# A change to a kernel

A Trainium2 kernel in Tile for eight cores. Each change is traced through the code before it is run; then its result is given, and at the end why.

## The inputs

From the reference program:

~~~python
kernel_name = 'mk_sandwich_d1_jaxref_r4_3895c6'
_drawn_inputs = setup_float32
def setup_float32(seed: int=0):
    np.random.seed(seed)
    _w = jnp.asarray
    def _L0_attn_setup():
        import jax, jax.numpy as jnp
        import numpy as np
        import math
        B, S, D = (4, 512, 256)
        H = 16
        HD = D // H
        DL = 64
        LAMBDA_DECAY = 0.01
        key = jax.random.key(0)
        ks = jax.random.split(key, 8)
        sc = lambda fan_in: 1.0 / math.sqrt(fan_in)
        return {'x': jax.random.normal(ks[0], (B, S, D), dtype=jnp.float32), 'W_q': jax.random.normal(ks[1], (D, D), dtype=jnp.float32) * sc(D), 'W_k': jax.random.normal(ks[2], (D, D), dtype=jnp.float32) * sc(D), 'W_v': jax.random.normal(ks[3], (D, D), dtype=jnp.float32) * sc(D), 'W_o': jax.random.normal(ks[4], (D, D), dtype=jnp.float32) * sc(D), 'W_down_kv': jax.random.normal(ks[5], (D, DL), dtype=jnp.float32) * sc(D), 'W_up_k': jax.random.normal(ks[6], (DL, D), dtype=jnp.float32) * sc(DL), 'W_up_v': jax.random.normal(ks[7], (DL, D), dtype=jnp.float32) * sc(DL)}
    _L0_attn_in = _L0_attn_setup()
    def _L0_ffn_setup():
        import jax, jax.numpy as jnp
        import numpy as np
        HIDDEN = 256
        N_ROUTED = 16
        N_SHARED = 2
        TOP_K = 2
        MID_R = HIDDEN // 4
        MID_S = HIDDEN // 2
        key = jax.random.key(0)
        ks = jax.random.split(key, 8)
        s = 0.02
        return {'x': jax.random.normal(ks[0], (2, 256, HIDDEN), dtype=jnp.float32), 'router_w': jax.random.normal(ks[1], (HIDDEN, N_ROUTED), dtype=jnp.float32) * s, 'wg_r': jax.random.normal(ks[2], (N_ROUTED, HIDDEN, MID_R), dtype=jnp.float32) * s, 'wu_r': jax.random.normal(ks[3], (N_ROUTED, HIDDEN, MID_R), dtype=jnp.float32) * s, 'wd_r': jax.random.normal(ks[4], (N_ROUTED, MID_R, HIDDEN), dtype=jnp.float32) * s, 'wg_s': jax.random.normal(ks[5], (N_SHARED, HIDDEN, MID_S), dtype=jnp.float32) * s, 'wu_s': jax.random.normal(ks[6], (N_SHARED, HIDDEN, MID_S), dtype=jnp.float32) * s, 'wd_s': jax.random.normal(ks[7], (N_SHARED, MID_S, HIDDEN), dtype=jnp.float32) * s}
    _L0_ffn_in = _L0_ffn_setup()
    _d = {'L0_attn_x': _L0_attn_in['x'], 'L0_attn_W_q': _L0_attn_in['W_q'], 'L0_attn_W_k': _L0_attn_in['W_k'], 'L0_attn_W_v': _L0_attn_in['W_v'], 'L0_attn_W_o': _L0_attn_in['W_o'], 'L0_attn_W_down_kv': _L0_attn_in['W_down_kv'], 'L0_attn_W_up_k': _L0_attn_in['W_up_k'], 'L0_attn_W_up_v': _L0_attn_in['W_up_v'], 'L0_ffn_router_w': _L0_ffn_in['router_w'], 'L0_ffn_wg_r': _L0_ffn_in['wg_r'], 'L0_ffn_wu_r': _L0_ffn_in['wu_r'], 'L0_ffn_wd_r': _L0_ffn_in['wd_r'], 'L0_ffn_wg_s': _L0_ffn_in['wg_s'], 'L0_ffn_wu_s': _L0_ffn_in['wu_s'], 'L0_ffn_wd_s': _L0_ffn_in['wd_s']}
    _x0 = _d['L0_attn_x']
    _d['L0_attn_x'] = jax.random.normal(jax.random.fold_in(jax.random.key(0), 1), (2, 2048, 256), dtype=_x0.dtype)
    del _x0
    return _d
def setup_float32(seed=0):
    import zlib
    import numpy as np
    out = dict(_drawn_inputs(seed))
    spreads = {}
    factors = {}
    for name, (base, spread) in spreads.items():
        noise = np.random.default_rng([zlib.crc32(name.encode()), seed]).standard_normal(out[name].shape)
        drawn = base * np.exp(spread * noise) if base else spread * noise
        out[name] = jnp.asarray(drawn.astype(out[name].dtype))
    for name, factor in factors.items():
        out[name] = (out[name] * factor).astype(out[name].dtype)
    return out
def setup_inputs():
    return {k: jnp.asarray(v).astype(jnp.bfloat16) for k, v in setup_float32(0).items()}
~~~

## The kernel

This version passes the check below.

~~~python
import math
from contextlib import ExitStack
import ml_dtypes
import numpy as np
import concourse.bass as bass
from concourse import mybir
F32 = mybir.dt.float32
BF = mybir.dt.bfloat16
U32 = mybir.dt.uint32
ALU = mybir.AluOpType
ACTF = mybir.ActivationFunctionType
AX = mybir.AxisListType
LAM = 0.01
EPS = 1e-5
def input_shard_spec():
    return {"L0_attn_x": ("core_a", None, None)}
def _tables():
    t = np.zeros((4, 128, 12), np.float32)
    lq = math.log(1.0 / 16.0)
    for c in range(4):
        for p in range(128):
            before = p % 32 < 16
            row = [-LAM, lq] if before else [LAM, -LAM * 511 + lq]
            row += [LAM, -LAM * 511] if before else [-LAM, 0.0]
            row += [math.exp(LAM * 511) if before else 0.0, 0.0 if before else math.exp(LAM * 511)]
            for r in (1, 2, 3):
                if c + r < 4:
                    row.append(0.0 if before else math.exp(-LAM * (512 * r - 511)))
                else:
                    row.append(math.exp(-LAM * (512 * (4 - r) - 511)) if before else 0.0)
            t[c, p, : len(row)] = row
    return t
def kernel(tc, ins, outs):
    nc = tc.nc
    np_bf = ml_dtypes.bfloat16
    x = ins["L0_attn_x"]
    out = outs[0]
    tab_d = nc.inline_tensor(_tables(), name="facs")
    ident_d = nc.inline_tensor(np.eye(128).astype(np_bf), name="ident_bf")
    identf_d = nc.inline_tensor(np.eye(128).astype(np.float32), name="ident_f32")
    jj, ii = np.meshgrid(np.arange(128), np.arange(128), indexing="ij")
    dm_d = nc.inline_tensor(np.exp(-2 * LAM * np.maximum(jj - ii, 0)).astype(np.float32), name="dmat")
    sel = np.zeros((16, 8, 128), np.float32)
    for m in range(8):
        sel[2 * m, m, :64] = 1
        sel[2 * m + 1, m, 64:] = 1
    sel_d = nc.inline_tensor(sel.reshape(16, 1024).astype(np_bf), name="selmat")
    with ExitStack() as es:
        wp = es.enter_context(tc.sbuf_pool(name="wp", bufs=1))
        sb = es.enter_context(tc.sbuf_pool(name="sb", bufs=2))
        pp = es.enter_context(tc.sbuf_pool(name="pp", bufs=4))
        pa = es.enter_context(tc.psum_pool(name="pa", bufs=1))
        def W(shape, dt, name):
            return wp.tile(shape, dt, name=name)
        xs = [W([128, 4, 256], BF, f"x{r}") for r in range(4)]
        pid = nc.sync.partition_id()
        def load_x(r):
            nc.sync.dma_start(
                out=xs[r][:],
                in_=x[0, bass.ds(((pid + r) % 4) * 512, 512), :].rearrange("(a p) d -> p a d", p=128),
            )
        wk = W([128, 2, 256], BF, "wk")
        wv = W([128, 2, 256], BF, "wv")
        wq = W([128, 2, 256], BF, "wq")
        wd = W([128, 2, 64], BF, "wd")
        wuk = W([64, 256], BF, "wuk")
        wuv = W([64, 256], BF, "wuv")
        ident = W([128, 128], BF, "ident")
        identf = W([128, 128], F32, "identf")
        tab = W([128, 12], F32, "tab")
        dm = W([128, 1, 128], F32, "dm")
        load_x(0)
        nc.scalar.dma_start(out=wk[:], in_=ins["L0_attn_W_k"][:, :].rearrange("(k p) d -> p k d", p=128))
        nc.scalar.dma_start(out=wv[:], in_=ins["L0_attn_W_v"][:, :].rearrange("(k p) d -> p k d", p=128))
        nc.scalar.dma_start(out=ident[:], in_=ident_d[:, :])
        nc.sync.dma_start(
            out=tab[:], in_=tab_d[bass.ds(pid % 4, 1), :, :].rearrange("a p f -> p (a f)")
        )
        nc.scalar.dma_start(out=wd[:], in_=ins["L0_attn_W_down_kv"][:, :].rearrange("(k p) d -> p k d", p=128))
        nc.scalar.dma_start(out=wq[:], in_=ins["L0_attn_W_q"][:, :].rearrange("(k p) d -> p k d", p=128))
        nc.sync.dma_start(out=wuk[:], in_=ins["L0_attn_W_up_k"][:, :])
        nc.sync.dma_start(out=wuv[:], in_=ins["L0_attn_W_up_v"][:, :])
        load_x(1)
        nc.sync.dma_start(out=dm[:, 0, :], in_=dm_d[:, :])
        load_x(2)
        load_x(3)
        wo = W([128, 2, 256], BF, "wo")
        rw = W([128, 2, 16], BF, "rw")
        wg = W([128, 2, 1280], BF, "wg")
        wu = W([128, 2, 1280], BF, "wu")
        wdn = W([128, 10, 256], BF, "wdn")
        selt = W([16, 1024], BF, "selt")
        nc.sync.dma_start(out=identf[:], in_=identf_d[:, :])
        nc.sync.dma_start(out=wo[:], in_=ins["L0_attn_W_o"][:, :].rearrange("(k p) n -> p k n", p=128))
        nc.sync.dma_start(out=rw[:], in_=ins["L0_ffn_router_w"][:, :].rearrange("(k p) e -> p k e", p=128))
        for dst, r_, s_ in ((wg, "L0_ffn_wg_r", "L0_ffn_wg_s"), (wu, "L0_ffn_wu_r", "L0_ffn_wu_s")):
            for k in range(2):
                nc.sync.dma_start(
                    out=dst[:, k, 0:1024].rearrange("p (e m) -> p e m", m=64),
                    in_=ins[r_][:, k * 128 : (k + 1) * 128, :].rearrange("e p m -> p e m"),
                )
                nc.sync.dma_start(
                    out=dst[:, k, 1024:1280].rearrange("p (e m) -> p e m", m=128),
                    in_=ins[s_][:, k * 128 : (k + 1) * 128, :].rearrange("e p m -> p e m"),
                )
        nc.sync.dma_start(
            out=wdn[:, 0:8, :],
            in_=ins["L0_ffn_wd_r"][:, :, :].rearrange("e m d -> (e m) d").rearrange("(t p) d -> p t d", p=128),
        )
        nc.sync.dma_start(out=wdn[:, 8:10, :], in_=ins["L0_ffn_wd_s"][:, :, :].rearrange("n p d -> p n d"))
        nc.sync.dma_start(out=selt[:], in_=sel_d[:, :])
        es.enter_context(
            tc.manual_schedule(
                engines={
                    mybir.EngineType.PE,
                    mybir.EngineType.Activation,
                    mybir.EngineType.DVE,
                    mybir.EngineType.Pool,
                }
            )
        )
        mhalf = W([128, 4], F32, "mhalf")
        nc.vector.memset(mhalf[:], -0.5)
        warm = W([128, 4], F32, "warm")
        io512 = W([128, 512], F32, "io512")
        nc.gpsimd.iota(io512[:], pattern=[[1, 512]], base=0, channel_multiplier=0, allow_small_or_imprecise_dtypes=True)
        io16 = io512[:, 0:16]
        facq = W([128, 512], F32, "facq")
        fack = W([128, 512], F32, "fack")
        vs = W([128, 16, 16, 32], BF, "vs")
        qs = W([128, 4, 512], BF, "qs")
        kp = W([128, 4, 512], BF, "kp")
        km = W([128, 4, 512], BF, "km")
        ko = W([128, 4, 3, 512], BF, "ko")
        def banks(pool):
            def get(dt=F32):
                return pool.tile([128, 512 if dt == F32 else 1024], dt, name="w", tag="w")[:]
            return get
        def dup(ap):
            p = ap.shape[0]
            n = ap.shape[1] // 16
            return ap.rearrange("p (h d) -> p h d", d=16).unsqueeze(2).to_broadcast([p, n, 2, 16])
        def stats(blocks, name):
            n = len(blocks)
            st = sb.tile([128, n, 6], F32, name=name + "st", tag=f"st{n}", bufs=4)
            mv = sb.tile([128, n, 2], F32, name=name + "mv", tag=f"mv{n}", bufs=8)
            for i in range(n):
                nc.vector.bn_stats(st[:, i, :], blocks[i])
            for i in range(n):
                nc.vector.bn_aggr(mv[:, i, :], st[:, i, :])
            ve = sb.tile([128, n], F32, name=name + "ve", tag=f"ve{n}", bufs=4)
            nc.vector.tensor_scalar(ve[:], mv[:, :, 1], EPS, None, op0=ALU.add)
            rs = sb.tile([128, n], F32, name=name + "rs", tag=f"rs{n}", bufs=8)
            nc.gpsimd.tensor_tensor(rs[:], ve[:], mhalf[:, 0:n], op=ALU.pow)
            return mv, rs
        xns = [W([128, 4, 256], BF, f"xn{r}") for r in range(4)]
        xnT = [W([128, 2, 512], BF, f"xnT{r}") for r in range(4)]
        xst = {}
        def x_stats(r, half):
            xst[r, half] = stats([xs[r][:, 2 * half + i, :] for i in range(2)], "x")
        def x_norm(r, a, eng):
            mv, rs = xst[r, a // 2]
            i = a % 2
            eng.tensor_scalar(
                xns[r][:, a, :], xs[r][:, a, :], mv[:, i, 0:1], rs[:, i : i + 1], op0=ALU.subtract, op1=ALU.mult
            )
        def x_trans(r, half, bk, copy):
            p = bk(BF)
            for k in range(2):
                for i in range(2):
                    a = 2 * half + i
                    nc.tensor.transpose(
                        p[:, k * 256 + i * 128 : k * 256 + i * 128 + 128], xns[r][:, a, k * 128 : (k + 1) * 128], ident[:]
                    )
            copy(
                xnT[r][:, :, half * 256 : half * 256 + 256],
                p[:, 0:512].rearrange("p (k n) -> p k n", k=2),
            )
        wck = W([128, 2, 512], BF, "wck")
        wcv = W([128, 2, 256], BF, "wcv")
        wqd = W([128, 2, 512], BF, "wqd")
        def proj(p, w, r, g, c0, c1):
            for k in range(2):
                nc.tensor.matmul(
                    p[:, 0 : c1 - c0],
                    lhsT=w[:, k, g * 128 : (g + 1) * 128],
                    rhs=xnT[r][:, k, c0:c1],
                    start=k == 0,
                    stop=k == 1,
                )
        def k_out(dst, p, c0, c1, col):
            nc.vector.scalar_tensor_tensor(
                dst, p, tab[:, col : col + 1], fack[:, c0:c1], op0=ALU.mult, op1=ALU.mult
            )
        def prep_k0(g, bk):
            p = bk()
            proj(p, wck, 0, g, 0, 512)
            k_out(kp[:, g, 0:128], p[:, 0:128], 0, 128, 4)
            k_out(km[:, g, 128:512], p[:, 128:512], 128, 512, 5)
        def prep_k0_rest(g, bk):
            p = bk()
            proj(p, wck, 0, g, 128, 512)
            k_out(kp[:, g, 128:512], p[:, 0:384], 128, 512, 4)
        def prep_k(r, g, bk):
            p = bk()
            proj(p, wck, r, g, 0, 512)
            k_out(ko[:, g, r - 1, :], p, 0, 512, 5 + r)
        def prep_q(g, c0, c1, bk):
            p = bk()
            proj(p, wqd, 0, g, c0, c1)
            nc.vector.tensor_tensor(qs[:, g, c0:c1], p[:, 0 : c1 - c0], facq[:, c0:c1], op=ALU.mult)
        def prep_v(r, a2, bk, copy):
            p = bk()
            for a in (2 * a2, 2 * a2 + 1):
                for k in range(2):
                    nc.tensor.matmul(
                        p[:, (a % 2) * 256 : (a % 2) * 256 + 256],
                        lhsT=xnT[r][:, k, a * 128 : (a + 1) * 128],
                        rhs=wcv[:, k, :],
                        start=k == 0,
                        stop=k == 1,
                    )
            copy(
                vs[:, 4 * r + 2 * a2 : 4 * r + 2 * a2 + 2, :, 0:16],
                p.rearrange("p (a h d) -> p a h d", a=2, d=16),
            )
        order = []
        for a in range(4):
            if a < 3:
                order += [(a, g, r, h) for r in range(4) for g in range(4) for h in range(4)]
            else:
                order += [(a, g, r, h) for g in range(4) for r in range(4) for h in range(4)]
        tiles = []
        while order:
            n = 3 - len(tiles) % 2
            tiles.append(order[:n])
            order = order[n:]
        accs = {}
        def qk(ps, t, ti):
            n = 3 - ti % 2
            s = ps.tile([128, n, 512], F32, name="s", tag=f"s{n}")
            pt = pp.tile([128, n, 512], BF, name="p", tag=f"p{n}")
            for kk in range(4):
                for i, (a, g, r, h) in enumerate(t):
                    rows = slice(32 * h, 32 * h + 32)
                    cols = slice(kk * 128, kk * 128 + 128)
                    if r == 0:
                        kt = (kp if kk <= a else km)[rows, g, cols]
                    else:
                        kt = ko[rows, g, r - 1, cols]
                    nc.tensor.matmul(
                        s[:, i, cols], lhsT=kt, rhs=qs[rows, g, a * 128 : (a + 1) * 128], start=True, stop=True
                    )
            own = [i for i, (a, g, r, h) in enumerate(t) if r == 0]
            while own:
                n = sum(1 for i in own if t[i][0] == t[own[0]][0])
                a, i = t[own[0]][0], own[0]
                v = s[:, i : i + n, a * 128 : (a + 1) * 128]
                nc.vector.tensor_tensor(v, v, dm[:].to_broadcast([128, n, 128]), op=ALU.mult)
                own = own[n:]
            nc.scalar.activation(pt[:, 0 : len(t), :], s[:, 0 : len(t), :], ACTF.Exp)
            return pt
        def pv(t, pt):
            done = []
            for kk in range(4):
                for i, (a, g, r, h) in t:
                    if a not in accs:
                        accs[a] = pa.tile([128, 512], F32, name="acc", tag="acc")
                    nc.tensor.matmul(
                        accs[a][32 * h : 32 * h + 32, g * 128 : (g + 1) * 128],
                        lhsT=vs[:, 4 * r + kk, 4 * g + h, :],
                        rhs=pt[:, i, kk * 128 : (kk + 1) * 128],
                        start=(g, r, kk) == (0, 0, 0),
                        stop=(r, kk) == (3, 3),
                        skip_group_check=True,
                    )
            for _, (a, g, r, h) in t:
                if (r, h) == (3, 3):
                    if a == 3:
                        done.append((a, [g]))
                    elif g == 3:
                        done.append((a, [0, 1, 2, 3]))
            return done
        osb = {}
        def norm(a, gs, bk):
            if a not in osb:
                osb[a] = W([128, 256], BF, f"o_{a}")
            g0, n = gs[0], len(gs)
            u = sb.tile([128, 512], F32, name="u", tag="u")
            nc.vector.tensor_copy(u[:, 0 : n * 128], accs[a][:, g0 * 128 : (g0 + n) * 128])
            yield
            p = bk()
            for i in range(n):
                nc.tensor.transpose(p[:, i * 128 : (i + 1) * 128], u[:, i * 128 : (i + 1) * 128], identf[:])
            v = p[:, 0 : n * 128].rearrange("p (h d) -> p h d", d=32)
            rc = sb.tile([128, 16], F32, name="rc", tag="rc")
            nc.vector.reciprocal(rc[:, 0 : 4 * n], v[:, :, 16])
            nc.vector.tensor_tensor(
                osb[a][:, g0 * 64 : (g0 + n) * 64].rearrange("p (h d) -> p h d", d=16),
                v[:, :, 0:16],
                rc[:, 0 : 4 * n].unsqueeze(2).to_broadcast([128, 4 * n, 16]),
                op=ALU.mult,
            )
            yield
        def post(a, bk, tail):
            def T(shape, dt, name):
                return W(shape, dt, f"{name}_{a}")
            p = bk(BF)
            for k in range(2):
                nc.tensor.transpose(p[:, k * 128 : (k + 1) * 128], osb[a][:, k * 128 : (k + 1) * 128], ident[:])
            oT = T([128, 2, 128], BF, "oT")
            nc.vector.tensor_copy(oT[:].rearrange("p k n -> p (k n)"), p[:, 0:256])
            yield
            y = bk()[:, 0:256]
            for k in range(2):
                nc.tensor.matmul(y, lhsT=oT[:, k, :], rhs=wo[:, k, :], start=k == 0, stop=k == 1)
            mv1, rs1 = stats([y], "y")
            yield
            x1s = T([128, 256], F32, "x1s")
            nc.vector.scalar_tensor_tensor(x1s[:], y, rs1[:, 0:1], xs[0][:, a, :], op0=ALU.mult, op1=ALU.add)
            mv, rs = stats([x1s[:]], "z")
            yield
            x2 = T([128, 256], BF, "x2")
            nc.vector.tensor_scalar(x2[:], x1s[:], mv[:, 0, 0:1], rs[:, 0:1], op0=ALU.subtract, op1=ALU.mult)
            nb = T([128, 1], F32, "nb")
            nc.vector.tensor_tensor(nb[:], mv1[:, 0, 0:1], rs1[:, 0:1], op=ALU.mult)
            yield
            p = bk(BF)
            for k in range(2):
                nc.tensor.transpose(p[:, k * 128 : (k + 1) * 128], x2[:, k * 128 : (k + 1) * 128], ident[:])
            x2T = T([128, 2, 128], BF, "x2T")
            nc.vector.tensor_copy(x2T[:].rearrange("p k n -> p (k n)"), p[:, 0:256])
            yield
            def mid(w, m, cnt):
                p = bk()
                for i in range(cnt):
                    for k in range(2):
                        nc.tensor.matmul(
                            p[:, i * 128 : (i + 1) * 128],
                            lhsT=w[:, k, (m + i) * 128 : (m + i + 1) * 128],
                            rhs=x2T[:, k, :],
                            start=k == 0,
                            stop=k == 1,
                        )
                return p[:, 0 : cnt * 128]
            def gate(m, cnt):
                gp = mid(wg, m, cnt)
                w = cnt * 128
                th = sb.tile([128, 512], F32, name="th", tag="th")
                nc.scalar.activation(th[:, 0:w], gp, ACTF.Tanh, scale=0.5)
                t1 = sb.tile([128, 512], BF, name="t1", tag="t1")
                nc.vector.scalar_tensor_tensor(t1[:, 0:w], th[:, 0:w], 1.0, gp, op0=ALU.add, op1=ALU.mult)
                return t1[:, 0:w]
            hT = T([128, 10, 128], BF, "hT")
            lp = bk()[:, 0:16]
            for k in range(2):
                nc.tensor.matmul(lp, lhsT=x2T[:, k, :], rhs=rw[:, k, :], start=k == 0, stop=k == 1)
            mx = T([128, 1], F32, "mx")
            nc.vector.reduce_max(mx[:], lp, axis=AX.X)
            e = T([128, 16], F32, "e")
            nc.vector.tensor_scalar(e[:], lp, mx[:, 0:1], None, op0=ALU.subtract)
            nc.scalar.activation(e[:], e[:], ACTF.Exp)
            t1 = gate(8, 2)
            yield
            up = mid(wu, 8, 2)
            nc.vector.scalar_tensor_tensor(
                hT[:, 8:10, :].rearrange("p a n -> p (a n)"), t1, 0.5, up, op0=ALU.mult, op1=ALU.mult
            )
            top = T([128, 8], F32, "top")
            idx = T([128, 8], U32, "idx")
            sm = T([128, 1], F32, "sm")
            den = T([128, 1], F32, "den")
            idf = T([128, 2], F32, "idf")
            wt = T([128, 2], F32, "wt")
            nc.vector.max_with_indices(top[:], idx[:], e[:])
            nc.vector.reduce_sum(sm[:], e[:], axis=AX.X)
            nc.vector.reduce_sum(den[:], top[:, 0:2], axis=AX.X)
            nc.vector.tensor_copy(idf[:], idx[:, 0:2])
            if not tail:
                yield
            nc.vector.scalar_tensor_tensor(den[:], sm[:], 1e-9, den[:], op0=ALU.mult, op1=ALU.add)
            nc.vector.reciprocal(den[:], den[:])
            nc.vector.tensor_scalar(wt[:], top[:, 0:2], den[:, 0:1], 0.5, op0=ALU.mult, op1=ALU.mult)
            cb = T([128, 2, 16], BF, "cb")
            for j in range(2):
                nc.vector.tensor_scalar(
                    cb[:, j, :], io16, idf[:, j : j + 1], wt[:, j : j + 1], op0=ALU.is_equal, op1=ALU.mult
                )
            comb = T([128, 16], BF, "comb")
            nc.vector.tensor_tensor(comb[:], cb[:, 0, :], cb[:, 1, :], op=ALU.add)
            combT = T([16, 128], BF, "combT")
            yield
            for m in (0, 4):
                t1 = gate(m, 4)
                if m == 0:
                    p = bk(BF)
                    nc.tensor.transpose(p[0:16, 0:128], comb[:], ident[:])
                    nc.vector.tensor_copy(combT[:], p[0:16, 0:128])
                yield
                up = mid(wu, m, 4)
                t2 = sb.tile([128, 512], BF, name="t2", tag="t2")
                nc.vector.tensor_tensor(t2[:], t1, up, op=ALU.mult)
                yield
                cp = bk()
                for i in range(4):
                    nc.tensor.matmul(
                        cp[:, i * 128 : (i + 1) * 128],
                        lhsT=selt[:, (m + i) * 128 : (m + i + 1) * 128],
                        rhs=combT[:, :],
                        start=True,
                        stop=True,
                    )
                nc.vector.tensor_tensor(hT[:, m : m + 4, :].rearrange("p a n -> p (a n)"), t2[:], cp, op=ALU.mult)
                yield
            y = bk()[:, 0:256]
            for j, m in enumerate((8, 9, 0, 1, 2, 3, 4, 5, 6, 7)):
                nc.tensor.matmul(y, lhsT=hT[:, m, :], rhs=wdn[:, m, :], start=j == 0, stop=j == 9)
                if j == 5:
                    yield
            mv2, rs2 = stats([y], "y")
            yield
            t0 = T([128, 256], F32, "t0")
            nc.vector.scalar_tensor_tensor(t0[:], y, rs2[:, 0:1], x1s[:], op0=ALU.mult, op1=ALU.add)
            nc.vector.scalar_tensor_tensor(nb[:], mv2[:, 0, 0:1], rs2[:, 0:1], nb[:], op0=ALU.mult, op1=ALU.add)
            fin = T([128, 256], BF, "fin")
            nc.vector.tensor_scalar(fin[:], t0[:], nb[:, 0:1], None, op0=ALU.subtract)
            every = T([128, 8, 256], BF, "every")
            with tc.collective(replica_groups=[list(range(8))], shared_outs=[every[:]], sems=1) as cc:
                (recv,) = cc.sems
                cc.remote_dma_broadcast_einops(every[:], fin[:], remote_sem=recv, repeat="R p f -> S p R f")
                cc.wait_inc(recv, 16, acquire=[every[:]])
            o = out[:, :, :].rearrange("z s d -> (z s) d").rearrange("(r a p) d -> p r a d", r=8, p=128)
            nc.sync.dma_start(out=o[:, :, a, :], in_=every[:])
            yield
        V, S, G = nc.vector, nc.scalar, nc.gpsimd
        with tc.psum_pool(name="pw", bufs=7) as pw:
            bk = banks(pw)
            S.activation(warm[:], mhalf[:], ACTF.Exp)
            pj = bk()
            def warmup(n):
                for _ in range(n):
                    nc.tensor.matmul(
                        pj[:, 0:256], lhsT=wk[:, 0, 0:128], rhs=wv[:, 0, :], start=True, stop=True, skip_group_check=True
                    )
            wkvT = W([128, 2, 256], BF, "wkvT")
            p = bk()
            for dt_ in range(2):
                for k in range(2):
                    o = p[:, dt_ * 256 + k * 128 : dt_ * 256 + (k + 1) * 128]
                    nc.tensor.matmul(o, lhsT=wk[:, k, dt_ * 128 : (dt_ + 1) * 128], rhs=ident[:], start=True, stop=False)
                    nc.tensor.matmul(o, lhsT=wv[:, k, dt_ * 128 : (dt_ + 1) * 128], rhs=ident[:], start=False, stop=True)
            S.copy(wkvT[:].rearrange("p a b -> p (a b)"), p)
            S.activation(fack[:], io512[:], ACTF.Exp, bias=tab[:, 3:4], scale=tab[:, 2:3])
            x_stats(0, 0)
            x_stats(0, 1)
            wcT = W([64, 256], BF, "wcT")
            warmup(2)
            p = bk()
            for dt_ in range(2):
                nc.tensor.matmul(p[0:64, 0:256], lhsT=wd[:, dt_, :], rhs=wkvT[:, dt_, :], start=dt_ == 0, stop=dt_ == 1)
            S.copy(wcT[:], p[0:64, 0:256])
            S.activation(facq[:], io512[:], ACTF.Exp, bias=tab[:, 1:2], scale=tab[:, 0:1])
            warmup(2)
            pw0, pw1, pwv = bk(), bk(), bk()
            nc.tensor.matmul(pw0, lhsT=wcT[:, 0:128], rhs=dup(wuk[:]), start=True, stop=True)
            nc.tensor.matmul(pw1, lhsT=wcT[:, 128:256], rhs=dup(wuk[:]), start=True, stop=True)
            S.copy(wck[:, 0, :], pw0)
            for a in range(4):
                x_norm(0, a, V)
            x_trans(0, 0, bk, S.copy)
            S.copy(wck[:, 1, :], pw1)
            x_trans(0, 1, bk, V.tensor_copy)
            for k in range(2):
                nc.tensor.matmul(
                    pwv[:, k * 256 : (k + 1) * 256], lhsT=wcT[:, k * 128 : (k + 1) * 128], rhs=wuv[:], start=True, stop=True
                )
            S.copy(
                wqd[:].rearrange("p k n -> p (k n)").rearrange("p (h t d) -> p h t d", t=2, d=16),
                dup(wq[:].rearrange("p k n -> p (k n)")),
            )
            G.memset(vs[:, 0:4, :, 16:32], 1.0)
            x_stats(1, 0)
            x_stats(1, 1)
            prep_k0(0, bk)
            p = bk()
            for g in range(4):
                proj(p[:, g * 128 : (g + 1) * 128], wqd, 0, g, 0, 128)
            V.tensor_tensor(
                qs[:, :, 0:128],
                p.rearrange("p (g n) -> p g n", g=4),
                facq[:, 0:128].unsqueeze(1).to_broadcast([128, 4, 128]),
                op=ALU.mult,
            )
            S.copy(wcv[:].rearrange("p k n -> p (k n)"), pwv)
        for a in range(4):
            x_norm(1, a, G)
        G.memset(vs[:, 4:8, :, 16:32], 1.0)
        bg = []
        def at(pos, f, *args):
            bg.append((pos, lambda: f(*args)))
        with tc.psum_pool(name="ps", bufs=1, reuse_waits="tile") as ps:
            def bk(dt=F32):
                return ps.tile([128, 512 if dt == F32 else 1024], dt, name="m", tag="m", bufs=2)[:]
            at(0, prep_k0, 1, bk)
            at(1, prep_k0, 2, bk)
            at(1, prep_v, 0, 0, bk, S.copy)
            at(2, prep_v, 0, 1, bk, S.copy)
            at(2.5, prep_k0, 3, bk)
            for r in (1, 2, 3):
                b = 6.4 * r
                if r < 3:
                    def ahead(r=r):
                        x_stats(r + 1, 0)
                        x_stats(r + 1, 1)
                        for a in range(4):
                            x_norm(r + 1, a, G)
                        G.memset(vs[:, 4 * (r + 1) : 4 * (r + 2), :, 16:32], 1.0)
                    at(b - 5, ahead)
                at(b - 5, x_trans, r, 0, bk, V.tensor_copy)
                at(b - 4.2, x_trans, r, 1, bk, V.tensor_copy)
                at(b - 3.2, prep_k, r, 0, bk)
                at(b - 2, prep_k, r, 1, bk)
                at(b - 1, prep_v, r, 0, bk, V.tensor_copy)
                at(b, prep_v, r, 1, bk, V.tensor_copy)
                at(b + 0.8, prep_k, r, 2, bk)
                at(b + 2.4, prep_k, r, 3, bk)
            for g in range(4):
                at(21.5 + g, prep_q, g, 128, 512, bk)
                at(22 + g, prep_k0_rest, g, bk)
            bg.sort(key=lambda e: e[0])
            gens = []
            pend = []
            def chain(*gs):
                for g_ in gs:
                    yield from g_
            def drain():
                t, pt = pend.pop(0)
                for piece in sorted({b[0] for b in t}):
                    for a, gs in pv([(i, b) for i, b in enumerate(t) if b[0] == piece], pt):
                        nrm = norm(a, gs, bk)
                        next(nrm)
                        gens.append(chain(nrm, post(a, bk, False)) if a < 3 else nrm)
            for ti, t in enumerate(tiles):
                pend.append((t, qk(ps, t, ti)))
                while bg and bg[0][0] <= ti:
                    bg.pop(0)[1]()
                if gens and next(gens[0], 1) == 1:
                    gens.pop(0)
                    if gens:
                        next(gens[0])
                if len(pend) > 2:
                    drain()
            while pend:
                drain()
            for gen in gens:
                for _ in gen:
                    pass
        with tc.psum_pool(name="pt", bufs=7, reuse_waits="tile") as ptail:
            for _ in post(3, banks(ptail), True):
                pass
~~~

## The check

Each version is built for the chip and then run in the instruction-level simulator with its race detector on. The run must end, and the outputs must be finite and agree with the reference within bounds. A version can fail by a data race, a semaphore race, a deadlock, NaN or inf, wrong values, a read of memory that it has not written, or a refusal by the build. The simulator fills memory that was never written with NaN and refuses most reads of bytes that still belong to an earlier tile. Tile gives a tile its slot at its first write; tiles of one tag take their slots in the order in which the code first writes them, while other ready work may be reordered; a deadlock over slots is found when the kernel is built.

## Change 1, to the kernel above

~~~diff
--- before.py
+++ after.py
@@ -49,7 +49,6 @@
         wp = es.enter_context(tc.sbuf_pool(name="wp", bufs=1))
         sb = es.enter_context(tc.sbuf_pool(name="sb", bufs=2))
         pp = es.enter_context(tc.sbuf_pool(name="pp", bufs=4))
-        pa = es.enter_context(tc.psum_pool(name="pa", bufs=1))
         def W(shape, dt, name):
             return wp.tile(shape, dt, name=name)
         xs = [W([128, 4, 256], BF, f"x{r}") for r in range(4)]
@@ -121,6 +120,8 @@
         )
         mhalf = W([128, 4], F32, "mhalf")
         nc.vector.memset(mhalf[:], -0.5)
+        zero = W([128, 128], BF, "zero")
+        nc.vector.memset(zero[:], 0.0)
         warm = W([128, 4], F32, "warm")
         io512 = W([128, 512], F32, "io512")
         nc.gpsimd.iota(io512[:], pattern=[[1, 512]], base=0, channel_multiplier=0, allow_small_or_imprecise_dtypes=True)
@@ -195,20 +196,27 @@
         def prep_k0(g, bk):
             p = bk()
             proj(p, wck, 0, g, 0, 512)
-            k_out(kp[:, g, 0:128], p[:, 0:128], 0, 128, 4)
+            k_out(kp[:, g, 0:256], p[:, 0:256], 0, 256, 4)
             k_out(km[:, g, 128:512], p[:, 128:512], 128, 512, 5)
         def prep_k0_rest(g, bk):
             p = bk()
-            proj(p, wck, 0, g, 128, 512)
-            k_out(kp[:, g, 128:512], p[:, 0:384], 128, 512, 4)
+            proj(p, wck, 0, g, 256, 512)
+            k_out(kp[:, g, 256:512], p[:, 0:256], 256, 512, 4)
         def prep_k(r, g, bk):
             p = bk()
             proj(p, wck, r, g, 0, 512)
             k_out(ko[:, g, r - 1, :], p, 0, 512, 5 + r)
-        def prep_q(g, c0, c1, bk):
-            p = bk()
-            proj(p, wqd, 0, g, c0, c1)
-            nc.vector.tensor_tensor(qs[:, g, c0:c1], p[:, 0 : c1 - c0], facq[:, c0:c1], op=ALU.mult)
+        def prep_q(g0, half, bk):
+            p = bk()
+            c = slice(half * 256, half * 256 + 256)
+            for g in range(2):
+                proj(p[:, g * 256 : (g + 1) * 256], wqd, 0, g0 + g, c.start, c.stop)
+            nc.vector.tensor_tensor(
+                qs[:, g0 : g0 + 2, c],
+                p.rearrange("p (g n) -> p g n", g=2),
+                facq[:, c].unsqueeze(1).to_broadcast([128, 2, 256]),
+                op=ALU.mult,
+            )
         def prep_v(r, a2, bk, copy):
             p = bk()
             for a in (2 * a2, 2 * a2 + 1):
@@ -224,15 +232,14 @@
                 vs[:, 4 * r + 2 * a2 : 4 * r + 2 * a2 + 2, :, 0:16],
                 p.rearrange("p (a h d) -> p a h d", a=2, d=16),
             )
-        order = []
-        for a in range(4):
-            if a < 3:
-                order += [(a, g, r, h) for r in range(4) for g in range(4) for h in range(4)]
-            else:
-                order += [(a, g, r, h) for g in range(4) for r in range(4) for h in range(4)]
+        order = [(a, g, r, h) for r in range(4) for g in range(4) for a in range(2) for h in range(4)]
+        first = len(order)
+        order += [(a, g, r, h) for a in (2, 3) for g in range(4) for r in range(4) for h in range(4)]
         tiles = []
         while order:
             n = 3 - len(tiles) % 2
+            if sum(map(len, tiles)) < first:
+                n = min(n, first - sum(map(len, tiles)))
             tiles.append(order[:n])
             order = order[n:]
         accs = {}
@@ -260,20 +267,26 @@
                 own = own[n:]
             nc.scalar.activation(pt[:, 0 : len(t), :], s[:, 0 : len(t), :], ACTF.Exp)
             return pt
-        def pv(t, pt):
+        def keep_warm(acc, start):
+            nc.tensor.matmul(
+                acc[:], lhsT=zero[:], rhs=wck[:, 0, :], start=start, stop=False, skip_group_check=True
+            )
+        def pv(t, pt, pa):
             done = []
             for kk in range(4):
                 for i, (a, g, r, h) in t:
                     if a not in accs:
-                        accs[a] = pa.tile([128, 512], F32, name="acc", tag="acc")
+                        accs[a] = pa.tile([128, 512], F32, name="acc", tag=f"acc{a % 2 if a < 2 else 0}")
+                        keep_warm(accs[a], True)
                     nc.tensor.matmul(
                         accs[a][32 * h : 32 * h + 32, g * 128 : (g + 1) * 128],
                         lhsT=vs[:, 4 * r + kk, 4 * g + h, :],
                         rhs=pt[:, i, kk * 128 : (kk + 1) * 128],
-                        start=(g, r, kk) == (0, 0, 0),
+                        start=False,
                         stop=(r, kk) == (3, 3),
                         skip_group_check=True,
                     )
+            keep_warm(accs[a], False)
             for _, (a, g, r, h) in t:
                 if (r, h) == (3, 3):
                     if a == 3:
@@ -482,15 +495,7 @@
             x_stats(1, 0)
             x_stats(1, 1)
             prep_k0(0, bk)
-            p = bk()
-            for g in range(4):
-                proj(p[:, g * 128 : (g + 1) * 128], wqd, 0, g, 0, 128)
-            V.tensor_tensor(
-                qs[:, :, 0:128],
-                p.rearrange("p (g n) -> p g n", g=4),
-                facq[:, 0:128].unsqueeze(1).to_broadcast([128, 4, 128]),
-                op=ALU.mult,
-            )
+            prep_q(0, 0, bk)
             S.copy(wcv[:].rearrange("p k n -> p (k n)"), pwv)
         for a in range(4):
             x_norm(1, a, G)
@@ -498,16 +503,40 @@
         bg = []
         def at(pos, f, *args):
             bg.append((pos, lambda: f(*args)))
-        with tc.psum_pool(name="ps", bufs=1, reuse_waits="tile") as ps:
-            def bk(dt=F32):
-                return ps.tile([128, 512 if dt == F32 else 1024], dt, name="m", tag="m", bufs=2)[:]
-            at(0, prep_k0, 1, bk)
-            at(1, prep_k0, 2, bk)
-            at(1, prep_v, 0, 0, bk, S.copy)
-            at(2, prep_v, 0, 1, bk, S.copy)
-            at(2.5, prep_k0, 3, bk)
+        def chain(*gs):
+            for g_ in gs:
+                yield from g_
+        def one(pool, tag):
+            def get(dt=F32):
+                return pool.tile([128, 512 if dt == F32 else 1024], dt, name=tag, tag=tag)[:]
+            return get
+        gens = []
+        pend = []
+        def drain(pool):
+            t, pt = pend.pop(0)
+            for piece in sorted({b[0] for b in t}):
+                for a, gs in pv([(i, b) for i, b in enumerate(t) if b[0] == piece], pt, pool):
+                    bk = one(pool, f"m{a % 2}") if a > 1 else lambda *dt, a=a: late[a](*dt)
+                    nrm = norm(a, gs, bk)
+                    next(nrm)
+                    gens.append(chain(nrm, post(a, bk, False)) if a < 3 else nrm)
+        def step(i):
+            if len(gens) > i and next(gens[i], 1) == 1:
+                gens.pop(i)
+        late = {}
+        es2 = ExitStack()
+        ps = es2.enter_context(tc.psum_pool(name="ps", bufs=1, reuse_waits="tile"))
+        ntiles = sum(1 for t in tiles if t[0][0] < 2)
+        with tc.psum_pool(name="pa", bufs=1, reuse_waits="tile") as pa:
+            bk = one(pa, "m")
+            at(0, prep_v, 0, 0, bk, S.copy)
+            at(1, prep_v, 0, 1, bk, S.copy)
+            at(1.5, prep_k0, 1, bk)
+            at(2, prep_q, 2, 0, bk)
+            at(3, prep_k0, 2, bk)
+            at(5, prep_k0, 3, bk)
             for r in (1, 2, 3):
-                b = 6.4 * r
+                b = 12.8 * r
                 if r < 3:
                     def ahead(r=r):
                         x_stats(r + 1, 0)
@@ -515,46 +544,50 @@
                         for a in range(4):
                             x_norm(r + 1, a, G)
                         G.memset(vs[:, 4 * (r + 1) : 4 * (r + 2), :, 16:32], 1.0)
-                    at(b - 5, ahead)
-                at(b - 5, x_trans, r, 0, bk, V.tensor_copy)
-                at(b - 4.2, x_trans, r, 1, bk, V.tensor_copy)
-                at(b - 3.2, prep_k, r, 0, bk)
-                at(b - 2, prep_k, r, 1, bk)
-                at(b - 1, prep_v, r, 0, bk, V.tensor_copy)
-                at(b, prep_v, r, 1, bk, V.tensor_copy)
-                at(b + 0.8, prep_k, r, 2, bk)
-                at(b + 2.4, prep_k, r, 3, bk)
+                    at(b - 6, ahead)
+                at(b - 8, x_trans, r, 0, bk, V.tensor_copy)
+                at(b - 6.8, x_trans, r, 1, bk, V.tensor_copy)
+                at(b - 5, prep_k, r, 0, bk)
+                at(b - 3, prep_k, r, 1, bk)
+                at(b - 1.8, prep_v, r, 0, bk, V.tensor_copy)
+                at(b - 0.8, prep_v, r, 1, bk, V.tensor_copy)
+                at(b + 2, prep_k, r, 2, bk)
+                at(b + 4, prep_k, r, 3, bk)
             for g in range(4):
-                at(21.5 + g, prep_q, g, 128, 512, bk)
-                at(22 + g, prep_k0_rest, g, bk)
+                at(33 + 4 * g, prep_k0_rest, g, bk)
+            for g in range(2):
+                at(35 + 4 * g, prep_q, 2 * g, 1, bk)
             bg.sort(key=lambda e: e[0])
-            gens = []
-            pend = []
-            def chain(*gs):
-                for g_ in gs:
-                    yield from g_
-            def drain():
-                t, pt = pend.pop(0)
-                for piece in sorted({b[0] for b in t}):
-                    for a, gs in pv([(i, b) for i, b in enumerate(t) if b[0] == piece], pt):
-                        nrm = norm(a, gs, bk)
-                        next(nrm)
-                        gens.append(chain(nrm, post(a, bk, False)) if a < 3 else nrm)
-            for ti, t in enumerate(tiles):
+            for ti, t in enumerate(tiles[:ntiles]):
                 pend.append((t, qk(ps, t, ti)))
                 while bg and bg[0][0] <= ti:
                     bg.pop(0)[1]()
-                if gens and next(gens[0], 1) == 1:
-                    gens.pop(0)
-                    if gens:
-                        next(gens[0])
                 if len(pend) > 2:
-                    drain()
+                    drain(pa)
+            assert not bg
+            ti = ntiles
+            while pend and pend[0][0][0][0] < 2:
+                if ti < ntiles + 2:
+                    pend.append((tiles[ti], qk(ps, tiles[ti], ti)))
+                    ti += 1
+                drain(pa)
+        with tc.psum_pool(name="pb", bufs=1, reuse_waits="tile") as pb:
+            late[0], late[1] = one(pb, "m0"), one(pb, "m1")
+            while ti < len(tiles):
+                t = tiles[ti]
+                pend.append((t, qk(ps, t, ti)))
+                step(0)
+                if ti % 2:
+                    step(1)
+                if len(pend) > 2:
+                    drain(pb)
+                ti += 1
             while pend:
-                drain()
+                drain(pb)
             for gen in gens:
                 for _ in gen:
                     pass
+        es2.close()
         with tc.psum_pool(name="pt", bufs=7, reuse_waits="tile") as ptail:
             for _ in post(3, banks(ptail), True):
                 pass
~~~

### Trace

1. Inventory, in the diff's order.
 - The outer `pa` pool (one bank) goes.
 - `zero` [128,128] BF is added and memset on VectorE.
 - `prep_k0` now writes `kp` 0:256, and `prep_k0_rest` writes 256:512.
 - `prep_q(g0, half, bk)` handles two groups by 256 columns.
 - `order` interleaves a=0 and a=1, and `tiles` gets a cut at `first`.
 - `keep_warm` is added. `pv` takes a pool, uses `start=False` and tags `acc0`/`acc1`.
 - The preface calls `prep_q(0, 0, bk)`.
 - Helpers `one`, `drain(pool)`, `step` and `late` are added.
 - Pools become `ps` (s3, s2), then `pa` (acc0, acc1, m), then `pb` (acc0, m0, m1), then `pt`.
 - All `at` positions are new, and two main loops replace one.

2. Banks. The preface uses `pw` with 7. Then `ps` holds 3+2=5, and `pa` adds 3 for 8. `pb` also adds 3 for 8. `pt` has 7 after `es2.close()`. The Trainium skill gives 8 banks per partition, so each phase fits. Closing order is pa, pb, ps, which is last in, first out.

3. Tile list. `first` = 4·4·2·4 = 128. Sizes go 3,2,3,2. 25 pairs give 125 entries, and tile 50 takes 3, reaching exactly 128, so `ntiles` = 51. Tile 51 has size 2 and begins at entry 128. The last tile, 102, has one entry in an s3 tile, and the activation reads only `0 : len(t)`. `qk` uses the same parity by `ti`, so shapes agree throughout.

4. Mixed tiles. Tile 1 is entries 3,4: (a0,h3), (a1,h0). `own` = [0,1], so it makes one run with n=1 at columns 0:128 and one at 128:256. Runs of equal a are four long, so no tile of three holds a broken run. Within one tile each i is its own bank and keeps one h, so no bank sees two row tiles inside a tile.

5. Are `kp` and `qs` ready? For a=0 and a=1, `kk <= a` needs `kp` 0:256, and kk above a needs `km` 128:512. Both come from `prep_k0`. Background work with position p runs after `qk(ceil p)`.
 - g=1 starts at entry 8, tile 3. `prep_k0(1)` at 1.5 runs after qk 2.
 - g=2 starts at entry 16, tile 6. `prep_k0(2)` is at 3 and `prep_q(2,0)` at 2.
 - g=3 starts at entry 24, tile 9. `prep_k0(3)` is at 5.
 - `qs` for g 0,1 comes from the preface, columns 0:256.
 Every read is behind its write.

6. Remote blocks.
 - r=1 (b=12.8): entry 32 is in tile 12. x_trans runs at 4.8 and 6, prep_k g0 at 7.8. g1 is tile 16 against 9.8, g2 tile 19 against 14.8, g3 tile 22 against 16.8. V is at 11 and 12; tile 12 is drained at ti=14.
 - r=2 (b=25.6): entry 64 is in tile 25. The `ahead` at 6.8 precedes x_trans at 17.6. Keys g0..g3 at 20.6, 22.6, 27.6, 29.6 precede tiles 25, 28, 32, 35. V at 23.8 and 24.8 precedes the drain at 27.
 - r=3 (b=38.4): `ahead` at 19.6 precedes x_trans at 30.4. Keys at 33.4, 35.4, 40.4, 42.4 precede tiles 38, 41, 44, 48. V at 36.6 and 37.6 precedes the drain at 40.
 The ones columns of `vs` for r=2 and r=3 come from the same `ahead` calls, and those for r=1 from the preface's `G.memset`. `prep_k0_rest` ends at 45 and `prep_q` half 1 at 39, so `assert not bg` holds and a=2 at tile 51 finds both.

7. `prep_q` shapes. `p` splits into two 256-column halves, one bank in all. The second `start` clears bits only after the first half's pair is complete. Data stays, as the Trainium skill's PSUM page says that `first_mm` clears bits and not data. The broadcast of `facq[:, c]` is [128,2,256], matching `qs[:, g0:g0+2, c]`.

8. Accumulation. Could `start=False` add onto stale data? `keep_warm(accs[a], True)` multiplies `zero` by finite `wck[:, 0, :]`, writes zeros over 128×512 and sets every bit of the bank. Later matmuls therefore add onto zero. The closing `keep_warm(accs[a], False)` adds zero again. Both operands are BF16, K=128, M=128, N=512, which is legal. All writers of that bank use all four row groups, so the row-tile collision does not arise. The last matmul before the read has `stop=False`; the PSUM page says `last_mm` has no effect on hardware, and the call carries `skip_group_check=True`. How the builder treats that is not printed; the passing code already reads a bank with open groups at a=3.

9. Boundary between loops. After ti=50 `pend` is [49,50]. Tile 51 is appended and 49 drained: a=0 ends (entry 123), `next(nrm)` copies `accs[0]` to `u` and stops before `bk()`. Tile 52 is appended and 50 drained: a=1 ends. Now `pend[0]` is tile 51 with a=2, and the loop stops at ti=53. `late` is filled before the first `step`. No read of `accs[0]` or `accs[1]` follows the close of `pa`. The lambda binds `a=a` and forwards `BF`.

10. One-slot tags. Could a holder be released only later in code? A chain takes 19 calls. Chain 0 steps on ti 53..71. Chain 1 steps on odd ti 53..69 (9 calls), then 72..81. Chain 2 is created at ti=78 (tile 76), steps at 79, then 82..99. So `m0` passes from chain 0 to chain 2 only after chain 0 is gone. The a=3 norms first take `m1` at 85, after chain 1 ends at 81. Inside `post`, each bank (`osb` transpose, `x2` transpose, lp, gp, comb transpose, up, cp, y) has its last reader written before the next `bk()`; y spans yields, but no other taker of the tag runs there. That closes the one-slot question.

11. `u` has 2 slots. Writes: a0, a1, a2 (ti 78), then a3 g0 at 84, g1 at 91, g2 at 97, g3 in the last drain. Transposes are at 53, 53, 79, 85, 93, 100, and for a3 g3 in the `for gen in gens` loop after the last drain. Each write finds the one two before already read.

12. `t1`, 2 slots: chain 0 at 59, 62, 65, chain 1 at 65, 72. The ones from 59 and 62 are consumed at 60 and 63, and the one from 65 at 66. `t2`: 63, 66, 73, 76, all consumed one step on. `mv1` and `rs1` with 8 slots take three per chain. `pp` holds at most three pending tiles with four slots per tag.

13. `accs[3]` shares `acc0` with `accs[2]`. At ti=78, piece a=2 is finished and its `u` copy issued by `next(nrm)` before piece a=3 calls `keep_warm(accs[3], True)`. The release lies behind. Partial a=3 reads alternate with zero adds over the whole bank; the values stay and tile dependencies order the two engines.

14. Collectives still come in the order 0, 1, 2, 3 on every core (ti 70, 80, 98, tail), and `every` is a separate tile each time. SBUF grows by 256 bytes per partition for `zero`.

15. Weighing. No missing producer, slot cycle or bank excess was found. The riskiest new access is the `start=False` accumulation into `accs[a]`, closed by `keep_warm(accs[a], True)`. The remaining doubt is the group state that the last `stop=False` leaves, and the pool handover from `pa` to `pb`. The forecast is a pass.

Verdict before the run: it passes the check (chance of passing: 86 in 100).

### Result

The version passed the check.

## Why change 1 passed

A near version read memory that it had not written, or went out of bounds:

~~~text
concourse.bass_interp.WorkerFailure: Worker process crashed during simulation: 1 (exit code 1), 2 (exit code 1), 3 (exit code 1), 4 (exit code 1), 5 (exit code 1), 6 (exit code 1), 7 (exit code 1), 8 (exit code 1)
Worker 1 raised RuntimeError: Attempt to read data for psum tensor acc_365 (id: 18) accessed memory that's potentially conflicting with
- w_273 (line 138, id: 9)
(The other workers' errors are in this exception's `raised`, and on stderr.)
~~~

From that version to this one:

~~~diff
--- before.py
+++ after.py
@@ -268,4 +268,8 @@
             nc.scalar.activation(pt[:, 0 : len(t), :], s[:, 0 : len(t), :], ACTF.Exp)
             return pt
+        def keep_warm(acc, start):
+            nc.tensor.matmul(
+                acc[:], lhsT=zero[:], rhs=wck[:, 0, :], start=start, stop=False, skip_group_check=True
+            )
         def pv(t, pt, pa):
             done = []
@@ -274,15 +278,14 @@
                     if a not in accs:
                         accs[a] = pa.tile([128, 512], F32, name="acc", tag=f"acc{a % 2 if a < 2 else 0}")
+                        keep_warm(accs[a], True)
                     nc.tensor.matmul(
                         accs[a][32 * h : 32 * h + 32, g * 128 : (g + 1) * 128],
                         lhsT=vs[:, 4 * r + kk, 4 * g + h, :],
                         rhs=pt[:, i, kk * 128 : (kk + 1) * 128],
-                        start=(g, r, kk) == (0, 0, 0),
+                        start=False,
                         stop=(r, kk) == (3, 3),
                         skip_group_check=True,
                     )
-            nc.tensor.matmul(
-                accs[a][:, 0:256], lhsT=zero[:], rhs=wv[:, 0, :], start=False, stop=False, skip_group_check=True
-            )
+            keep_warm(accs[a], False)
             for _, (a, g, r, h) in t:
                 if (r, h) == (3, 3):
~~~

The easiest place to break is the accumulator bank. `pv` now issues every real matmul with `start=False`, and a closing zero matmul runs over columns that no group has reached. The PSUM page says that a matmul without `first_mm` adds where the written bit is set. So wherever an earlier tile may have left the bit set, this tile must write the byte, or clear its bit by a start, before that.

`keep_warm(accs[a], True)` does it directly after `pa.tile(...)`. It writes zeros over all 128 partitions and 512 columns and sets the bits. Each later product adds onto zero, and `keep_warm(accs[a], False)` adds zero.

The near version had no such first write. Its groups started at `(g, r, kk) == (0, 0, 0)`. Its closing matmul took `accs[a][:, 0:256]` with `start=False`. After tile 0, only h 0 to 2 of g 0 were written: partitions 0:96, columns 0:128. The zero matmul also reached partitions 96:128 and columns 128:256. The starts had cleared the bank's bits in partitions 0:96 only, so in partitions 96:128 it could add onto what was there. Those bytes still belonged to a `w` tile of the closed `pw` pool, which fits the message's `acc_365` against `w_273`. The message does not name the instruction, so that matmul is the likely reader.

The deciding rule is the simulator's refusal to read an earlier tile's bytes, stated in the check, together with the PSUM page's accumulate rule.

On a chip. No chip run of this version is shown, and a pass in the simulator leaves that open.

The trace in hindsight. The forecast was right. Step 8 decided it: the opening `keep_warm` covers the bank that all `start=False` matmuls use. Recounting confirmed 51 tiles before the boundary, tile 102 with one entry, 19 calls per chain, and chain 2 created at 78. Step 12 is incomplete: its `t1` list for chain 1 stops at 72 and leaves out the gate at 75, it omits chain 2, and of the two `t1` tiles written at 65 only chain 0's is consumed at 66, chain 1's at 67; the slots still hold. The result settles, for the simulator only, the doubts of steps 8 and 15: the group state that the last `stop=False` leaves and the handover from `pa` to `pb`. Step 8 noted that the builder's handling of group state is not printed.

To carry over. When a filler matmul with `start=False` is added to a shared PSUM accumulator, check that every partition and column it covers was already written by that same tile or has had its bit cleared by a start, starting from its first use and not only where real groups finish.
